# A change to a kernel

A Trainium2 kernel in raw Bass. Each change is traced through the code before it is run; then its result is given, and at the end why.

## The inputs

From the reference program:

~~~python
kernel_name = 'mk_xattn_ffn_d1_seqx_r2_c2380f'
_drawn_inputs = setup_inputs
def setup_inputs(seed: int=0):
    np.random.seed(seed)
    _w = jnp.asarray
    def _rec_inputs():
        import jax
        import jax.numpy as jnp
        _rk = jax.random.key(seed)
        x = -0.0003929 + 0.9999 * jax.random.normal(jax.random.fold_in(_rk, 1), (8, 512, 2048), jnp.float32)
        _lenS = 512 - jax.random.randint(jax.random.fold_in(_rk, 7), (8,), 0, max(1, 512 // 4) + 1, jnp.int32)
        _lenS2 = 512 - jax.random.randint(jax.random.fold_in(_rk, 8), (8,), 0, max(1, 512 // 4) + 1, jnp.int32)
        _ctx_4096P = jax.random.normal(jax.random.fold_in(_rk, 11), (8, 16, 2048), jnp.float32)
        _ctx_4096c = jax.random.dirichlet(jax.random.fold_in(_rk, 511), 0.3 * jnp.ones((16,), jnp.float32), (8, 512))
        _ctx_4096t = jnp.einsum('bsk,bkd->bsd', _ctx_4096c, _ctx_4096P)
        _ctx_4096t = _ctx_4096t * jax.lax.rsqrt(jnp.mean(jnp.square(_ctx_4096t)) + 1e-12) * 0.953939
        ctx_4096 = 2.81802e-05 + 1.00001 * (_ctx_4096t + 0.3 * jax.random.normal(jax.random.fold_in(_rk, 611), (8, 512, 2048), jnp.float32))
        return (x, ctx_4096)
    x, ctx_4096 = _rec_inputs()
    def _L0_xattn_setup():
        import jax, jax.numpy as jnp
        import numpy as np
        EMB_DIM = 256
        HEADS = 8
        key = jax.random.key(seed)
        kq, kk, kv = jax.random.split(key, 3)
        B, C, N = (8, EMB_DIM, 2048)
        q = jax.random.normal(kq, (B, C, N), dtype=jnp.float32)
        k = jax.random.normal(kk, (B, C, N), dtype=jnp.float32)
        v = jax.random.normal(kv, (B, C, N), dtype=jnp.float32)
        return {'q': q, 'k': k, 'v': v}
    _L0_xattn_all = _L0_xattn_setup()
    _L0_xattn_in = {k: v for k, v in _L0_xattn_all.items() if k in ()}
    del _L0_xattn_all
    def _L0_ffn_setup():
        import jax, jax.numpy as jnp
        import numpy as np
        LORA_SCALE = 16.0 / jnp.sqrt(16.0)
        TOP_K = 2
        key = jax.random.key(seed)
        k1, k2, k3, k4 = jax.random.split(key, 4)
        B_, S, D, O, E, R = (4, 1024, 2048, 2048, 4, 16)
        x = jax.random.normal(k1, (B_, S, D), dtype=jnp.float32)
        router_w = jax.random.normal(k2, (E, D), dtype=jnp.float32) * 0.02
        A = jax.random.normal(k3, (E, R, D), dtype=jnp.float32) * 0.02
        B = jax.random.normal(k4, (O,), dtype=jnp.float32)
        B = jax.random.normal(k4, (E, O, R), dtype=jnp.float32) * 0.02
        return {'x': x, 'router_w': router_w, 'A': A, 'B': B}
    _L0_ffn_all = _L0_ffn_setup()
    _L0_ffn_in = {k: v for k, v in _L0_ffn_all.items() if k in ('router_w', 'A', 'B')}
    del _L0_ffn_all
    return {'x': x, 'ctx_4096': ctx_4096, 'L0_ffn_router_w': _L0_ffn_in['router_w'], 'L0_ffn_A': _L0_ffn_in['A'], 'L0_ffn_B': _L0_ffn_in['B']}
def setup_inputs(seed=0):
    import zlib
    import numpy as np
    out = dict(_drawn_inputs(seed))
    spreads = {}
    factors = {}
    for name, (base, spread) in spreads.items():
        noise = np.random.default_rng([zlib.crc32(name.encode()), seed]).standard_normal(out[name].shape)
        drawn = base * np.exp(spread * noise) if base else spread * noise
        out[name] = jnp.asarray(drawn.astype(out[name].dtype))
    for name, factor in factors.items():
        out[name] = (out[name] * factor).astype(out[name].dtype)
    return out
~~~

## The kernel

This version passes the check below. Parts that the changes do not touch are left out, as marked.

~~~python
from contextlib import ExitStack
import concourse.bass as bass
from concourse import mybir
P = 128
ALU = mybir.AluOpType
ACT = mybir.ActivationFunctionType
AX = mybir.AxisListType
F32 = mybir.dt.float32
F32R = mybir.dt.float32r
BF16 = mybir.dt.bfloat16
EPS = 1e-5
LORA_SCALE = 4.0
G = 4
CH = 4
NCH = G * CH
DH = 64
E = 4
R = 16
ER = E * R
NQ = ER + E + 1
COL_SUM = ER + E
COL_SQ = 72
COL_BEATS = 74
COL_RANK = COL_BEATS + 2 * E * E
COL_GREC = COL_RANK + E
COL_GSCALE = COL_GREC + 2
COL_MID = COL_GSCALE + 2
VW = P + 2
C_IDENT = 0
C_ONES = P
C_ORDER = 2 * P
C_HALF = 2 * P + 2 * E * E
C_WIDTH = C_HALF + 2
def after(eng, sem, value):
    if value > 0:
        eng.wait_ge(sem, value)
def xattn_lora_moe_kernel(nc, x, xt, ctxt, wt, bt, consts, out):
    N = x.shape[-1]
    NT = x.shape[0] * x.shape[1] // P
    NP = NT // 2
    W = N // G
# ... lines 42 to 44 left out
    FIRST = -10
    LAST = 4 * NT + 20
    with ExitStack() as stack:
        def sb(name, shape, dt=F32):
            return stack.enter_context(nc.sbuf_tensor(name, shape, dt))
        def bank(name, shape=(P, 512)):
            return stack.enter_context(nc.psum_tensor(name, list(shape), F32))
        def sem(name):
            return stack.enter_context(nc.semaphore(name))
        ctx_sb = sb("ctx_sb", [P, 4, NCH // 2, VW, 2])
        ek_sb = sb("ek_sb", [P, 2, NCH, P])
        x_sb = sb("x_sb", [P, 4, N])
        y_sb = sb("y_sb", [P, 8, NCH, P])
        attnT = sb("attnT", [P, 4, W])
        sq_a = sb("sq_a", [P, 2, H2])
# ... lines 60 to 62 left out
        max_n = sb("max_n", [P, 2, P])
# ... lines 64 to 67 left out
        rz = sb("rz", [P, 2])
        bn_parts = sb("bn_parts", [P, 4, G, 6])
        bn_out = sb("bn_out", [P, 4, 2])
# ... lines 71 to 79 left out
        var2e = sb("var2e", [P, 2])
        rstd2 = sb("rstd2", [P, 2])
        logits = sb("logits", [P, 2, E])
        lmax = sb("lmax", [P, 2])
        below_max = sb("below_max", [P, 2, E])
        beats_m = sb("beats_m", [P, 2, E, 2 * E])
        gexp = sb("gexp", [P, 2, E])
        gsel = sb("gsel", [P, 2, E])
        gsum = sb("gsum", [P, 2])
        gates = sb("gates", [P, 2, E])
        mid = sb("mid", [P, 2, 2 * ER])
        midT = sb("midT", [P, 2, 2 * P], F32R)
        cst = sb("cst", [P, C_WIDTH])
        w_sb = sb("w_sb", [P, NCH, NQ])
        w_mean = sb("w_mean", [P, ER + E])
        b_hi = sb("b_hi", [P, N], F32R)
        b_lo = sb("b_lo", [P, N], F32R)
        ident = cst[:, C_IDENT:C_IDENT + P]
        ones = cst[:, C_ONES:C_ONES + P]
        order_mask = cst[:, C_ORDER:C_ORDER + 2 * E * E]
        minus_half = cst[:, C_HALF:C_HALF + 1]
        b_rows = sq_a[:].rearrange("p h n -> p (h n)")
        kv_ps = [bank("kv_ps0"), bank("kv_ps1")]
        raw_ps = [bank("raw_ps0", (P, 2, 256)), bank("raw_ps1", (P, 2, 256))]
        num_ps = bank("num_ps", (P, 2, 512))
        delta_ps = bank("delta_ps", (P, 2, 512))
        max_ps = delta_ps[:, 0, 0:P]
        ctx_landed = [sem(f"ctx_landed{i}") for i in range(4)]
        x_landed = [sem(f"x_landed{i}") for i in range(4)]
        y_landed = [sem(f"y_landed{i}") for i in range(8)]
        out_stored = [sem(f"out_stored{i}") for i in range(8)]
        last_stored = sem("last_stored")
        cst_landed = sem("cst_landed")
        w_landed = sem("w_landed")
        b_landed = sem("b_landed")
        maxT_done = sem("maxT_done")
        kmaxT_done = sem("kmaxT_done")
        kv_done = sem("kv_done")
        num_done = sem("num_done")
        raw_done = sem("raw_done")
        sq_done = sem("sq_done")
        sq_folded = sem("sq_folded")
        sq_summed = sem("sq_summed")
# ... lines 123 to 136 left out
        b_hi_made = sem("b_hi_made")
        max_made = sem("max_made")
        kmax_made = sem("kmax_made")
        bn_parts_made = sem("bn_parts_made")
        bn_made = sem("bn_made")
# ... lines 142 to 144 left out
        rz_made = sem("rz_made")
# ... lines 146 to 148 left out
        b_lo_made = sem("b_lo_made")
# ... lines 150 to 152 left out
        logits_made = sem("logits_made")
        lmax_made = sem("lmax_made")
# ... lines 155 to 159 left out
        gsum_made = sem("gsum_made")
        grec_made = sem("grec_made")
        gscale_made = sem("gscale_made")
# ... lines 163 to 172 left out
        rstd2_made = sem("rstd2_made")
        def tile_at(q, offset):
            t, g = divmod(q - offset, 4)
            return (t, g) if 0 <= t < NT else (None, g)
        def tile_in(q, offset):
            t, g = divmod(q - offset, 4)
            return t if g == 0 and 0 <= t < NT else None
        def pair_in(q, offset):
            p, r = divmod(q - offset, 8)
            return p if r == 0 and 0 <= p < NP else None
        def delta_at(q):
            p, i = divmod(q - 22, 8)
            return (p, i) if 0 <= p < NP else (None, i)
        def adds_until(q):
            return max(0, min((q - 22) // 2, 4 * NP))
        def chunks(g):
            return slice(g * CH, (g + 1) * CH)
        def cols(g):
            return slice(g * W, (g + 1) * W)
        def pair_slots(p):
            return slice(2 * (p % 4), 2 * (p % 4) + 2)
        block = stack.enter_context(nc.Block())
        @block.sync
        def _(sp):
            PIECES = 2
            CP = NCH // 2 // PIECES
            XW = N // PIECES
            YC = NCH // PIECES
            def load_ctx(t, k):
                c = slice(k * CP, (k + 1) * CP)
                sp.dma_start(ctx_sb[:, t % 4, c, :, :].rearrange("p a c b -> p a (c b)"),
                             ctxt[t][:, c, :, :].rearrange("p a c b -> p a (c b)")).then_inc(ctx_landed[t % 4], 16)
            def load_x(t, k):
                c = slice(k * XW, (k + 1) * XW)
                sp.dma_start(x_sb[:, t % 4, c], x_rows[t * P:(t + 1) * P, c]).then_inc(x_landed[t % 4], 16)
            def load_y(t, k):
                c = slice(k * YC, (k + 1) * YC)
                sp.dma_start(y_sb[:, t % 8, c, :], xt[t][:, c, :]).then_inc(y_landed[t % 8], 16)
            def store(t, k):
                c = slice(k * YC, (k + 1) * YC)
                sp.dma_start(out[t, :, c, :].rearrange("p j c -> p (j c)"),
                             y_sb[:, t % 8, c, :].rearrange("p j c -> p (j c)")).then_inc(out_stored[t % 8], 16)
            def store_last(i):
                c = slice(4 * i, 4 * i + 4)
                sp.dma_start(out[NT - 2:NT, :, c, :].rearrange("t p j c -> p t (j c)"),
                             y_sb[:, pair_slots(NP - 1), c, :].rearrange("p t j c -> p t (j c)")
                             ).then_inc(last_stored, 16)
            def whole(load, t):
                for k in range(PIECES):
                    load(t, k)
            def quarters_done(q, offset):
                return min(q - offset + 1, 4 * NT)
            sp.dma_start(cst[:], consts).then_inc(cst_landed, 16)
            whole(load_ctx, 0)
            whole(load_x, 0)
            whole(load_ctx, 1)
            sp.dma_start(w_sb[:], wt).then_inc(w_landed, 16)
            whole(load_x, 1)
            whole(load_ctx, 2)
            whole(load_y, 0)
            sp.dma_start(b_rows, bt).then_inc(b_landed, 16)
            whole(load_y, 1)
            whole(load_x, 2)
            whole(load_ctx, 3)
            STEP = 4 // PIECES
            for q in range(0, 4 * NT + 28, STEP):
                last = q + STEP - 1
                p, r = divmod(q - 26, 8)
                if 0 <= p < NP - 1:
                    t, k = 2 * p + r // STEP % 2, r // (2 * STEP)
                    after(sp, raw_done, quarters_done(q - 1, 8))
                    sp.wait_ge(out_made, 4 * p + 4 // PIECES * (k + 1))
                    store(t, k)
                t, r = divmod(q + 10, 4)
                if 3 <= t < NT:
                    after(sp, num_done, 4 * (t - 4) + r + STEP)
                    load_x(t, r // STEP)
                t, r = divmod(q, 4)
                if 2 <= t < NT:
                    after(sp, raw_done, quarters_done(q, 8))
                    if t >= 8:
                        sp.wait_ge(out_stored[t % 8], 16 * PIECES * (t // 8))
                    load_y(t, r // STEP)
                t, r = divmod(q + 16, 4)
                if t < NT:
                    sp.wait_ge(kv_done, 4 * (t - 4) + r + STEP)
                    load_ctx(t, r // STEP)
            for i in range(4):
                sp.wait_ge(out_made, 4 * (NP - 1) + i + 1)
                store_last(i)
            for k in range(8):
                uses = len(range(k, NT - 2, 8))
                sp.wait_ge(out_stored[k], 16 * PIECES * uses)
            sp.wait_ge(last_stored, 16 * 4)
        @block.gpsimd
        def _(pool):
            def shift(t, g):
                if t is None:
                    return
                if g == 0:
                    pool.wait_ge(row_made, t + 1)
                after(pool, kv_done, 4 * (t - 2) + g + 1)
                pool.tensor_tensor(ek_sb[:, t % 2, chunks(g), :].rearrange("p (a b) c -> p a b c", b=2),
                                   ctx_sb[:, t % 4, 2 * g:2 * g + 2, 1:P + 1, :].rearrange("p a c b -> p a b c"),
                                   kmax_row[:, t % 2, :].unsqueeze(1).unsqueeze(1).to_broadcast([P, 2, 2, P]),
                                   ALU.subtract).then_inc(shifted, 1)
            def add_x(t, g):
                if t is None:
                    return
                if g == 0:
                    pool.wait_ge(y_landed[t % 8], 32 * (t // 8 + 1))
                pool.wait_ge(attn_made, 4 * t + g + 1)
                y = y_sb[:, t % 8, chunks(g), :].rearrange("p j c -> p (j c)")
                pool.tensor_tensor(y, attnT[:, g, :], y, ALU.add).then_inc(x1_made, 1)
            def root1(t):
                if t is None:
                    return
                i = t % 4
                pool.wait_ge(var1e_made, t + 1)
                pool.tensor_tensor(rstd1[:, i:i + 1], var1e[:, i:i + 1], minus_half, ALU.pow).then_inc(rstd1_made, 1)
            def root2(p):
                if p is None:
                    return
                pool.wait_ge(negmean2_made, p + 1)
                pool.tensor_tensor(mean_sq[:], negmean2[:], negmean2[:], ALU.mult).then_inc(mean_sq_made, 1)
                pool.wait_ge(ex2_made, p + 1)
                pool.wait_ge(mean_sq_made, p + 1)
                pool.tensor_tensor(var2e[:], ex2[:], mean_sq[:], ALU.subtract).then_inc(var2e_made, 1)
                pool.wait_ge(var2e_made, p + 1)
                pool.tensor_tensor(rstd2[:], var2e[:], minus_half.to_broadcast([P, 2]),
                                   ALU.pow).then_inc(rstd2_made, 1)
            pool.memset(kv_sb[:], 0.0).then_inc(kv_zeroed, 1)
            pool.wait_ge(kv_zeroed, 1)
            for h in range(2):
                den = h * (DH + 1) + DH
                pool.memset(kv_sb[h * DH:(h + 1) * DH, :, den:den + 1], 1.0).then_inc(kv_ones_made, 1)
                pool.wait_ge(kv_ones_made, h + 1)
            pool.wait_ge(cst_landed, 16)
            for q in range(FIRST, LAST + 1, 2):
                root1(tile_in(q, 2))
                root2(pair_in(q, 18))
                for k in range(2):
                    shift(*tile_at(q + k, -2))
                    add_x(*tile_at(q + k, 6))
        @block.tensor
        def _(pe):
            def turn_max(t):
                if t is None:
                    return
                pe.wait_ge(max_made, 2 * t + 2)
                after(pe, out_made, adds_until(4 * t - 4))
                pe.transpose(max_ps, max_n[:, t % 2, :], ident).then_inc(maxT_done, 1)
            def spread_kmax(t):
                if t is None:
                    return
                pe.wait_ge(kmax_made, t + 1)
                after(pe, kv_copied, 2 * t - 2)
                pe.transpose(kv_ps[t % 2][:, P:2 * P], kmax[:, t % 2:t % 2 + 1].to_broadcast([P, P]),
                             ident).then_inc(kmaxT_done, 1)
            def kv(t, g):
                if t is None:
                    return
                if g == 0:
# ... lines 336 to 339 left out
                for j in range(g * CH, (g + 1) * CH):
                    for h in range(2):
                        d = slice(h * DH, (h + 1) * DH)
                        v = slice(h * (DH + 1), (h + 1) * (DH + 1))
                        mm = pe.matmul(kv_ps[t % 2][d, h:h + DH + 1], ek_sb[:, t % 2, j, d],
# ... lines 345 to 389 left out
            def sum_squares(t):
                if t is None:
                    return
                p, odd = divmod(t, 2)
                pe.wait_ge(sq_summed, t + 1)
                pe.matmul(raw_ps[p % 2][:, odd, COL_SQ:COL_SQ + 2], sq_sum[:, t % 2, :], ones[:, 0:2],
                          start=False, stop=True, skip_group_check=True).then_inc(sq_done, 1)
            def turn_mid(p):
                if p is None:
                    return
                pe.wait_ge(mid_made, 2 * p + 2)
                for d in range(2):
                    pe.transpose(raw_ps[p % 2][:, d, COL_MID:COL_MID + P], mid[:, d, :], ident).then_inc(midT_done, 1)
            def delta(p, i):
                if p is None:
                    return
                if i == 0:
                    pe.wait_ge(lo_made, p + 1)
                    if p == 0:
                        pe.wait_ge(b_hi_made, 1)
                        pe.wait_ge(b_lo_made, 4)
                if i % 2 == 0:
                    after(pe, out_made, 4 * p + i // 2)
# ... lines 413 to 419 left out
            def sum_w():
                pe.wait_ge(w_landed, 16)
                for j in range(NCH):
                    mm = pe.matmul(raw_ps[1][:, 0, 0:NQ], ones, w_sb[:, j, :], start=(j == 0), stop=(j == NCH - 1))
                mm.then_inc(w_summed, 1)
# ... lines 425 to 444 left out
        def _(act):
            def spread_row(t):
                if not 0 <= t < NT:
                    return
                act.wait_ge(kmaxT_done, t + 1)
                after(act, shifted, 4 * (t - 1))
                act.activation(kmax_row[:, t % 2, :], kv_ps[t % 2][:, P:2 * P], ACT.Copy).then_inc(row_made, 1)
            def sum_x(t):
                if not 0 <= t < NT or t % 2 == 0:
                    return
                act.wait_ge(x_landed[t % 4], 32 * (t // 4 + 1))
                after(act, x_squared, t // 2)
                act.activation(junk[:], x_sb[:, t % 4, :], ACT.Copy,
                               accum_out=x_sum[:, t % 4:t % 4 + 1]).then_inc(x_summed, 1)
            def square_x(t):
                if not 0 <= t < NT or t % 2 == 0:
                    return
                act.wait_ge(negmean1_made, t // 2 + 1)
                act.activation(junk[:], x_sb[:, t % 4, :], ACT.Square, bias=negmean1[:, t % 4:t % 4 + 1],
                               accum_out=x_sq[:, t % 4:t % 4 + 1]).then_inc(x_squared, 1)
            def keys(t, h):
                if not 0 <= t < NT:
                    return
                act.wait_ge(shifted, 4 * t + 2 * h + 2)
                k = ek_sb[:, t % 2, 8 * h:8 * h + 8, :].rearrange("p j c -> p (j c)")
                act.activation(k, k, ACT.Exp).then_inc(ek_made, 1)
            def queries(t, h):
                if not 0 <= t < NT:
                    return
                act.wait_ge(nbias1_made, t + 1)
                half = x_sb[:, t % 4, h * H2:(h + 1) * H2]
                act.activation(half, half, ACT.Exp, bias=nbias1[:, t % 4:t % 4 + 1],
                               scale=rstd1[:, t % 4:t % 4 + 1]).then_inc(q_made, 1)
            def square_x1(t, h):
                if not 0 <= t < NT:
                    return
                act.wait_ge(x1_made, 4 * t + 2 * h + 2)
                after(act, sq_folded, t if h else t - 1)
                if t == 0 and h == 0:
                    act.wait_ge(b_lo_made, 4)
                to = sq_b[:] if h else sq_a[:, t % 2, :]
                act.activation(to, y_sb[:, t % 8, 8 * h:8 * h + 8, :].rearrange("p j c -> p (j c)"),
                               ACT.Square).then_inc(sq_made, 1)
            def copy_kv(t):
                if not 0 <= t < NT:
                    return
                act.wait_ge(rz_made, 2 * t + 2)
                after(act, num_done, 4 * (t - 1))
                if t == 0:
                    act.wait_ge(kv_ones_made, 2)
                for h in range(2):
                    d = slice(h * DH, (h + 1) * DH)
                    act.activation(kv_sb[d, t % 2, h * (DH + 1):h * (DH + 1) + DH], kv_ps[t % 2][d, 1:DH + 1], ACT.Copy,
                                   scale=rz[d, t % 2:t % 2 + 1]).then_inc(kv_copied, 1)
            def copy_squares(t):
                if not 0 <= t < NT:
                    return
                act.wait_ge(sq_folded, t + 1)
                after(act, sq_done, t - 1)
                act.activation(sq_sum[:, t % 2, :], kv_ps[(t + 1) % 2][:, 2 * P:3 * P], ACT.Copy,
                               scale=1.0 / 32.0).then_inc(sq_summed, 1)
            def gate_exp(p):
                if p is None:
                    return
                act.wait_ge(rstd2_made, p + 1)
                act.wait_ge(below_made, p + 1)
                for d in range(2):
                    act.activation(gexp[:, d, :], below_max[:, d, :], ACT.Exp,
                                   scale=rstd2[:, d:d + 1]).then_inc(gexp_made, 1)
            def mid_high(p):
                if p is None:
                    return
                act.wait_ge(midT_done, 2 * p + 2)
                after(act, delta_done, 8 * (p - 1))
                act.activation(midT[:, p % 2, :].rearrange("p (d c) -> p d c", d=2),
                               raw_ps[p % 2][:, :, COL_MID:COL_MID + P], ACT.Copy).then_inc(hi_made, 1)
            act.wait_ge(cst_landed, 16)
            act.activation(junk[:, 0:P], ident, ACT.Exp).then_inc(tables_loaded, 1)
            act.wait_ge(tables_loaded, 1)
            for q in range(FIRST, LAST + 1, 2):
                T = q // 4
                if q % 4 == 0:
# ... lines 527 to 529 left out
                    spread_row(T + 1)
                    mid_high(pair_in(q, 20))
                    square_x1(T - 2, 0)
                    queries(T - 1, 0)
                    sum_x(T + 1)
                else:
                    keys(T, 1)
                    square_x1(T - 2, 1)
                    gate_exp(pair_in(q, 18))
                    queries(T - 1, 1)
                    square_x(T + 1)
                if q == 4:
                    act.wait_ge(w_summed, 1)
                    act.activation(w_mean[:], raw_ps[1][:, 0, 0:ER + E], ACT.Copy,
                                   scale=1.0 / N).then_inc(w_mean_made, 1)
                if q == 2:
                    act.wait_ge(b_landed, 16)
                    act.activation(b_hi[:], b_rows, ACT.Copy).then_inc(b_hi_made, 1)
        @block.vector
        def _(dve):
            def max_part(t, g):
                if t is None:
                    return
                if g == 0:
                    dve.wait_ge(ctx_landed[t % 4], 32 * (t // 4 + 1))
                    after(dve, maxT_done, t - 1)
                c = slice(g * 32, g * 32 + DH)
                dve.tensor_reduce(max_n[:, t % 2, c],
                                  ctx_sb[:, t % 4, :, 1 + g * 32:1 + DH + g * 32, :].rearrange("p a c b -> p c a b"),
                                  AX.XY, ALU.max).then_inc(max_made, 1)
            def max_whole(t):
                if t is None:
                    return
                dve.wait_ge(maxT_done, t + 1)
                after(dve, kmaxT_done, t - 1)
                dve.tensor_reduce(kmax[:, t % 2:t % 2 + 1], max_ps, AX.X, ALU.max).then_inc(kmax_made, 1)
            def bn_part(t, g):
                if t is None or t % 2:
                    return
                if g == 0:
                    dve.wait_ge(x_landed[t % 4], 32 * (t // 4 + 1))
                dve.bn_stats(bn_parts[:, t % 4, g, :], x_sb[:, t % 4, cols(g)]).then_inc(bn_parts_made, 1)
            def ln1_mean(t):
                if t is None or t % 2 == 0:
                    return
                dve.wait_ge(x_summed, t // 2 + 1)
                dve.tensor_scalar(negmean1[:, t % 4:t % 4 + 1], x_sum[:, t % 4:t % 4 + 1], -1.0 / N, None,
                                  ALU.mult).then_inc(negmean1_made, 1)
            def ln1_var(t):
                if t is None:
                    return
                i = t % 4
                if t % 2:
                    dve.wait_ge(x_squared, t // 2 + 1)
                    dve.tensor_scalar(var1e[:, i:i + 1], x_sq[:, i:i + 1], 1.0 / N, EPS, ALU.mult,
                                      ALU.add).then_inc(var1e_made, 1)
                else:
                    dve.wait_ge(bn_parts_made, 2 * t + 4)
                    dve.bn_aggr(bn_out[:, i, :], bn_parts[:, i, :, :].rearrange("p g s -> p (g s)")).then_inc(bn_made, 1)
                    dve.wait_ge(bn_made, t // 2 + 1)
                    dve.tensor_scalar(var1e[:, i:i + 1], bn_out[:, i, 1:2], EPS, None, ALU.add).then_inc(var1e_made, 1)
            def ln1_bias(t):
                if t is None:
                    return
                i = t % 4
                dve.wait_ge(rstd1_made, t + 1)
                if t % 2:
                    dve.tensor_scalar(nbias1[:, i:i + 1], negmean1[:, i:i + 1], rstd1[:, i:i + 1], None,
                                      ALU.mult).then_inc(nbias1_made, 1)
                else:
                    dve.tensor_scalar(nbias1[:, i:i + 1], bn_out[:, i, 0:1], rstd1[:, i:i + 1], -1.0, ALU.mult,
                                      ALU.mult).then_inc(nbias1_made, 1)
            def kv_recip(t):
                if t is None:
                    return
                dve.wait_ge(kv_done, 4 * t + 4)
                after(dve, kv_copied, 2 * t - 2)
                for h in range(2):
                    d = slice(h * DH, (h + 1) * DH)
                    den = h * (DH + 1)
                    dve.reciprocal(rz[d, t % 2:t % 2 + 1], kv_ps[t % 2][d, den:den + 1]).then_inc(rz_made, 1)
            heads = num_ps[:, :, 0:4 * (DH + 1)].rearrange("p b (k w) -> p b k w", w=DH + 1)
            def normalise(t, g):
                if t is None:
                    return
                dve.wait_ge(num_done, 4 * t + g + 1)
                dve.reciprocal(rden[:], heads[:, :, :, DH]).then_inc(rden_made, 1)
                dve.wait_ge(rden_made, 4 * t + g + 1)
                after(dve, x1_made, 4 * (t - 1) + g + 1)
                dve.tensor_tensor(attnT[:, g, :].rearrange("p (b k d) -> p b k d", b=2, d=DH),
                                  heads[:, :, :, 0:DH], rden[:].unsqueeze(3).to_broadcast([P, 2, CH, DH]),
                                  ALU.mult).then_inc(attn_made, 1)
            def add_delta(p, i):
                if p is None:
                    return
                dve.wait_ge(delta_done, 8 * p + i + 2)
                y = y_sb[:, pair_slots(p), 2 * i:2 * i + 4, :]
                dve.tensor_tensor(y, delta_ps[:].rearrange("p b (j t c) -> p t (b j) c", j=2, t=2), y,
                                  ALU.add).then_inc(out_made, 1)
            def gate_centre(p):
                raw = raw_ps[p % 2]
                dve.wait_ge(raw_done, 8 * p + 8)
                dve.wait_ge(sq_done, 2 * p + 2)
                dve.tensor_scalar(negmean2[:], raw[:, :, COL_SUM], -1.0 / N, None, ALU.mult).then_inc(negmean2_made, 1)
                dve.tensor_scalar(ex2[:], raw[:, :, COL_SQ], 1.0 / N, EPS, ALU.mult, ALU.add).then_inc(ex2_made, 1)
            def gate_logits(p):
                lg = raw_ps[p % 2][:, :, ER:ER + E]
                dve.wait_ge(raw_done, 8 * p + 8)
                dve.tensor_copy(logits[:], lg).then_inc(logits_made, 1)
                dve.tensor_reduce(lmax[:], lg, AX.X, ALU.max).then_inc(lmax_made, 1)
            def gate_below(p):
                dve.wait_ge(lmax_made, p + 1)
                dve.tensor_tensor(below_max[:], raw_ps[p % 2][:, :, ER:ER + E],
                                  lmax[:].unsqueeze(2).to_broadcast([P, 2, E]), ALU.subtract).then_inc(below_made, 1)
            def centre_weights():
                dve.wait_ge(w_mean_made, 1)
                w = w_sb[:, :, 0:ER + E]
                dve.tensor_tensor(w, w, w_mean[:].unsqueeze(1).to_broadcast([P, NCH, ER + E]),
                                  ALU.subtract).then_inc(w_centred, 1)
            def beats(p):
                return raw_ps[p % 2][:, :, COL_BEATS:COL_BEATS + 2 * E * E].rearrange("p t (i j) -> p t i j", i=E)
            def gate_beats(p, part):
                dve.wait_ge(logits_made, p + 1)
                them = raw_ps[p % 2][:, :, ER:ER + E].unsqueeze(2).to_broadcast([P, 2, E, E])
                it = logits[:].unsqueeze(3).to_broadcast([P, 2, E, E])
                dve.tensor_tensor(beats(p)[:, :, :, part * E:(part + 1) * E], them, it,
                                  ALU.is_ge if part else ALU.is_gt).then_inc(beats_made, 1)
            def gate_mask(p):
                dve.wait_ge(beats_made, 2 * p + 2)
                dve.tensor_tensor(beats_m[:].rearrange("p t i j -> p t (i j)"),
                                  raw_ps[p % 2][:, :, COL_BEATS:COL_BEATS + 2 * E * E],
                                  order_mask.unsqueeze(1).to_broadcast([P, 2, 2 * E * E]),
                                  ALU.mult).then_inc(beats_masked, 1)
            def rank(p):
                return raw_ps[p % 2][:, :, COL_RANK:COL_RANK + E]
            def gate_rank(p):
                dve.wait_ge(beats_masked, p + 1)
                dve.tensor_reduce(rank(p), beats_m[:], AX.X, ALU.add).then_inc(rank_made, 1)
            def gate_select(p):
                dve.wait_ge(rank_made, p + 1)
                dve.wait_ge(gexp_made, 2 * p + 2)
                dve.scalar_tensor_tensor(out=gsel[:], in0=rank(p), scalar=2.0, in1=gexp[:], op0=ALU.is_lt,
                                         op1=ALU.mult).then_inc(gsel_made, 1)
            def gate_sum(p):
                dve.wait_ge(gsel_made, p + 1)
                dve.tensor_reduce(gsum[:], gsel[:], AX.X, ALU.add).then_inc(gsum_made, 1)
            def gate_scale(p):
                grec = raw_ps[p % 2][:, :, COL_GREC]
                gscale = raw_ps[p % 2][:, :, COL_GSCALE]
                dve.wait_ge(gsum_made, p + 1)
                dve.reciprocal(grec, gsum[:]).then_inc(grec_made, 1)
                dve.wait_ge(grec_made, p + 1)
                dve.scalar_tensor_tensor(out=gscale, in0=grec, scalar=LORA_SCALE, in1=rstd2[:], op0=ALU.mult,
                                         op1=ALU.mult).then_inc(gscale_made, 1)
                dve.wait_ge(gscale_made, p + 1)
                dve.tensor_tensor(gates[:], gscale.unsqueeze(2).to_broadcast([P, 2, E]), gsel[:],
                                  ALU.mult).then_inc(gates_made, 1)
            def gate_mid(p):
                dve.wait_ge(gates_made, p + 1)
                after(dve, midT_done, 2 * p)
                for d in range(2):
                    dve.tensor_tensor(
                        mid[:, d, :].rearrange("p (k e r) -> p k e r", k=2, e=E),
                        raw_ps[p % 2][:, d, 0:ER].rearrange("p (e r) -> p e r", e=E).unsqueeze(1)
                        .to_broadcast([P, 2, E, R]),
                        gates[:, d, :].unsqueeze(1).unsqueeze(3).to_broadcast([P, 2, E, R]),
                        ALU.mult).then_inc(mid_made, 1)
            def mid_low(p):
                if p is None:
                    return
                dve.wait_ge(hi_made, p + 1)
                rows = slice(ER, 2 * ER)
                low = midT[rows, p % 2, :].rearrange("p (d c) -> p d c", d=2)
                dve.tensor_tensor(low, raw_ps[p % 2][rows, :, COL_MID:COL_MID + P], low.bitcast(F32),
                                  ALU.subtract).then_inc(lo_made, 1)
            for q in range(FIRST, LAST + 1, 2):
                a, b = pair_in(q, 16), pair_in(q, 18)
                kv_recip(tile_in(q, 4))
                max_whole(tile_in(q, -4))
                ln1_mean(tile_in(q, -2))
                normalise(*tile_at(q, 6))
                add_delta(*delta_at(q))
                normalise(*tile_at(q + 1, 6))
                mid_low(pair_in(q, 20))
                if a is not None:
                    gate_centre(a)
                if b is not None:
                    gate_rank(b)
                max_part(*tile_at(q, -8))
                if a is not None:
                    gate_logits(a)
                    gate_below(a)
                    gate_beats(a, 0)
                    gate_beats(a, 1)
                    gate_mask(a)
                if b is not None:
                    gate_select(b)
                    gate_sum(b)
                    gate_scale(b)
                    gate_mid(b)
                for k in range(2):
                    bn_part(*tile_at(q + k, -4))
                ln1_var(tile_in(q, 0))
                ln1_bias(tile_in(q, 2))
                if q == 6:
                    centre_weights()
                if q == 4:
                    dve.wait_ge(b_hi_made, 1)
                    for g in range(4):
                        dve.tensor_tensor(b_lo[:, cols(g)], b_rows[:, cols(g)], b_hi[:, cols(g)].bitcast(F32),
                                          ALU.subtract).then_inc(b_lo_made, 1)
_INS = ["x", "ctx_4096", "L0_ffn_router_w", "L0_ffn_A", "L0_ffn_B"]
def _layout(x, ctx, router_w, A, B):
    import numpy as np
    nb, c, n = x.shape
    nt = nb * c // P
    def turned(a):
        return np.asarray(a).reshape(nt, P, NCH, P).transpose(0, 3, 2, 1)
    ctxt = np.ones((nt, P, NCH // 2, VW, 2), np.float32)
    ctxt[..., 1:P + 1, :] = turned(ctx).reshape(nt, P, NCH // 2, 2, P).transpose(0, 1, 2, 4, 3)
    wt = np.ones((P, NCH, NQ), np.float32)
    wt[..., 0:ER] = np.asarray(A).reshape(ER, NCH, P).transpose(2, 1, 0)
    wt[..., ER:ER + E] = np.asarray(router_w).reshape(E, NCH, P).transpose(2, 1, 0)
    b = np.asarray(B).transpose(0, 2, 1).reshape(ER, n)
    bt = np.concatenate([b, b], axis=0)
    consts = np.zeros((P, C_WIDTH), np.float32)
    consts[:, C_IDENT:C_IDENT + P] = np.eye(P, dtype=np.float32)
# ... lines 757 to 764 left out
def kernel(**inputs):
# ... lines 766 to 772 left out
    for name, a in laid.items():
        a = np.ascontiguousarray(a)
        arrays[f"in_{name}_dram"] = a
        args.append(nc.dram_tensor(f"in_{name}_dram", a.shape, _mybir.dt.from_np(a.dtype), kind="ExternalInput").ap())
    shape = laid["xt"].shape
    args.append(nc.dram_tensor("out_0_dram", shape, _mybir.dt.float32, kind="ExternalOutput").ap())
# ... lines 779 to 783 left out
~~~

## The check

Each version is built for the chip and then run in the instruction-level simulator with its race detector on. The run must end, and the outputs must be finite and agree with the reference within bounds. A version can fail by a data race, a semaphore race, a deadlock, NaN or inf, wrong values, a read of memory that it has not written, or a refusal by the build. The simulator fills memory that was never written with NaN and refuses most reads of bytes that still belong to an earlier tile.

## Change 1, to the kernel above

~~~diff
--- before.py
+++ after.py
@@ -98,7 +98,7 @@
         ones = cst[:, C_ONES:C_ONES + P]
         order_mask = cst[:, C_ORDER:C_ORDER + 2 * E * E]
         minus_half = cst[:, C_HALF:C_HALF + 1]
-        b_rows = sq_a[:].rearrange("p h n -> p (h n)")
+        b_rows = y_sb[:, 7, :, :].rearrange("p j c -> p (j c)")
         kv_ps = [bank("kv_ps0"), bank("kv_ps1")]
         raw_ps = [bank("raw_ps0", (P, 2, 256)), bank("raw_ps1", (P, 2, 256))]
         num_ps = bank("num_ps", (P, 2, 512))
@@ -226,14 +226,14 @@
             whole(load_ctx, 0)
             whole(load_x, 0)
             whole(load_ctx, 1)
-            sp.dma_start(w_sb[:], wt).then_inc(w_landed, 16)
             whole(load_x, 1)
             whole(load_ctx, 2)
+            sp.dma_start(w_sb[:], wt).then_inc(w_landed, 16)
             whole(load_y, 0)
-            sp.dma_start(b_rows, bt).then_inc(b_landed, 16)
-            whole(load_y, 1)
             whole(load_x, 2)
             whole(load_ctx, 3)
+            whole(load_y, 1)
+            sp.dma_start(b_rows, bt).then_inc(b_landed, 16)
             STEP = 4 // PIECES
             for q in range(0, 4 * NT + 28, STEP):
                 last = q + STEP - 1
@@ -250,6 +250,8 @@
                 t, r = divmod(q, 4)
                 if 2 <= t < NT:
                     after(sp, raw_done, quarters_done(q, 8))
+                    if t == 7:
+                        sp.wait_ge(b_lo_made, 4)
                     if t >= 8:
                         sp.wait_ge(out_stored[t % 8], 16 * PIECES * (t // 8))
                     load_y(t, r // STEP)
@@ -309,17 +311,18 @@
                 pool.wait_ge(kv_ones_made, h + 1)
             pool.wait_ge(cst_landed, 16)
             for q in range(FIRST, LAST + 1, 2):
+                shift(*tile_at(q, -2))
+                add_x(*tile_at(q, 6))
+                root2(pair_in(q, 18))
+                shift(*tile_at(q + 1, -2))
                 root1(tile_in(q, 2))
-                root2(pair_in(q, 18))
-                for k in range(2):
-                    shift(*tile_at(q + k, -2))
-                    add_x(*tile_at(q + k, 6))
+                add_x(*tile_at(q + 1, 6))
         @block.tensor
         def _(pe):
             def turn_max(t):
                 if t is None:
                     return
-                pe.wait_ge(max_made, 2 * t + 2)
+                pe.wait_ge(max_made, 4 * t + 4)
                 after(pe, out_made, adds_until(4 * t - 4))
                 pe.transpose(max_ps, max_n[:, t % 2, :], ident).then_inc(maxT_done, 1)
             def spread_kmax(t):
@@ -480,8 +483,6 @@
                     return
                 act.wait_ge(x1_made, 4 * t + 2 * h + 2)
                 after(act, sq_folded, t if h else t - 1)
-                if t == 0 and h == 0:
-                    act.wait_ge(b_lo_made, 4)
                 to = sq_b[:] if h else sq_a[:, t % 2, :]
                 act.activation(to, y_sb[:, t % 8, 8 * h:8 * h + 8, :].rearrange("p j c -> p (j c)"),
                                ACT.Square).then_inc(sq_made, 1)
@@ -542,21 +543,21 @@
                     act.wait_ge(w_summed, 1)
                     act.activation(w_mean[:], raw_ps[1][:, 0, 0:ER + E], ACT.Copy,
                                    scale=1.0 / N).then_inc(w_mean_made, 1)
-                if q == 2:
+                if q == 8:
                     act.wait_ge(b_landed, 16)
                     act.activation(b_hi[:], b_rows, ACT.Copy).then_inc(b_hi_made, 1)
         @block.vector
         def _(dve):
-            def max_part(t, g):
+            def max_part(t, g, width=P // 4):
                 if t is None:
                     return
                 if g == 0:
                     dve.wait_ge(ctx_landed[t % 4], 32 * (t // 4 + 1))
                     after(dve, maxT_done, t - 1)
-                c = slice(g * 32, g * 32 + DH)
-                dve.tensor_reduce(max_n[:, t % 2, c],
-                                  ctx_sb[:, t % 4, :, 1 + g * 32:1 + DH + g * 32, :].rearrange("p a c b -> p c a b"),
-                                  AX.XY, ALU.max).then_inc(max_made, 1)
+                at = g * P // 4
+                dve.tensor_reduce(max_n[:, t % 2, at:at + width],
+                                  ctx_sb[:, t % 4, :, 1 + at:1 + at + width, :].rearrange("p a c b -> p c a b"),
+                                  AX.XY, ALU.max).then_inc(max_made, width // 32)
             def max_whole(t):
                 if t is None:
                     return
@@ -575,6 +576,12 @@
                 dve.wait_ge(x_summed, t // 2 + 1)
                 dve.tensor_scalar(negmean1[:, t % 4:t % 4 + 1], x_sum[:, t % 4:t % 4 + 1], -1.0 / N, None,
                                   ALU.mult).then_inc(negmean1_made, 1)
+            def ln1_aggr(t):
+                if t is None or t % 2:
+                    return
+                dve.wait_ge(bn_parts_made, 2 * t + 4)
+                dve.bn_aggr(bn_out[:, t % 4, :],
+                            bn_parts[:, t % 4, :, :].rearrange("p g s -> p (g s)")).then_inc(bn_made, 1)
             def ln1_var(t):
                 if t is None:
                     return
@@ -584,8 +591,6 @@
                     dve.tensor_scalar(var1e[:, i:i + 1], x_sq[:, i:i + 1], 1.0 / N, EPS, ALU.mult,
                                       ALU.add).then_inc(var1e_made, 1)
                 else:
-                    dve.wait_ge(bn_parts_made, 2 * t + 4)
-                    dve.bn_aggr(bn_out[:, i, :], bn_parts[:, i, :, :].rearrange("p g s -> p (g s)")).then_inc(bn_made, 1)
                     dve.wait_ge(bn_made, t // 2 + 1)
                     dve.tensor_scalar(var1e[:, i:i + 1], bn_out[:, i, 1:2], EPS, None, ALU.add).then_inc(var1e_made, 1)
             def ln1_bias(t):
@@ -599,21 +604,23 @@
                 else:
                     dve.tensor_scalar(nbias1[:, i:i + 1], bn_out[:, i, 0:1], rstd1[:, i:i + 1], -1.0, ALU.mult,
                                       ALU.mult).then_inc(nbias1_made, 1)
-            def kv_recip(t):
+            def kv_recip(t, h):
                 if t is None:
                     return
                 dve.wait_ge(kv_done, 4 * t + 4)
                 after(dve, kv_copied, 2 * t - 2)
-                for h in range(2):
-                    d = slice(h * DH, (h + 1) * DH)
-                    den = h * (DH + 1)
-                    dve.reciprocal(rz[d, t % 2:t % 2 + 1], kv_ps[t % 2][d, den:den + 1]).then_inc(rz_made, 1)
+                d = slice(h * DH, (h + 1) * DH)
+                den = h * (DH + 1)
+                dve.reciprocal(rz[d, t % 2:t % 2 + 1], kv_ps[t % 2][d, den:den + 1]).then_inc(rz_made, 1)
             heads = num_ps[:, :, 0:4 * (DH + 1)].rearrange("p b (k w) -> p b k w", w=DH + 1)
-            def normalise(t, g):
+            def invert(t, g):
                 if t is None:
                     return
                 dve.wait_ge(num_done, 4 * t + g + 1)
                 dve.reciprocal(rden[:], heads[:, :, :, DH]).then_inc(rden_made, 1)
+            def normalise(t, g):
+                if t is None:
+                    return
                 dve.wait_ge(rden_made, 4 * t + g + 1)
                 after(dve, x1_made, 4 * (t - 1) + g + 1)
                 dve.tensor_tensor(attnT[:, g, :].rearrange("p (b k d) -> p b k d", b=2, d=DH),
@@ -633,10 +640,11 @@
                 dve.tensor_scalar(negmean2[:], raw[:, :, COL_SUM], -1.0 / N, None, ALU.mult).then_inc(negmean2_made, 1)
                 dve.tensor_scalar(ex2[:], raw[:, :, COL_SQ], 1.0 / N, EPS, ALU.mult, ALU.add).then_inc(ex2_made, 1)
             def gate_logits(p):
-                lg = raw_ps[p % 2][:, :, ER:ER + E]
                 dve.wait_ge(raw_done, 8 * p + 8)
-                dve.tensor_copy(logits[:], lg).then_inc(logits_made, 1)
-                dve.tensor_reduce(lmax[:], lg, AX.X, ALU.max).then_inc(lmax_made, 1)
+                dve.wait_ge(sq_done, 2 * p + 2)
+                dve.tensor_copy(logits[:], raw_ps[p % 2][:, :, ER:ER + E]).then_inc(logits_made, 1)
+            def gate_max(p):
+                dve.tensor_reduce(lmax[:], raw_ps[p % 2][:, :, ER:ER + E], AX.X, ALU.max).then_inc(lmax_made, 1)
             def gate_below(p):
                 dve.wait_ge(lmax_made, p + 1)
                 dve.tensor_tensor(below_max[:], raw_ps[p % 2][:, :, ER:ER + E],
@@ -673,14 +681,16 @@
             def gate_sum(p):
                 dve.wait_ge(gsel_made, p + 1)
                 dve.tensor_reduce(gsum[:], gsel[:], AX.X, ALU.add).then_inc(gsum_made, 1)
+            def gate_recip(p):
+                dve.wait_ge(gsum_made, p + 1)
+                dve.reciprocal(raw_ps[p % 2][:, :, COL_GREC], gsum[:]).then_inc(grec_made, 1)
             def gate_scale(p):
-                grec = raw_ps[p % 2][:, :, COL_GREC]
+                dve.wait_ge(grec_made, p + 1)
+                dve.scalar_tensor_tensor(out=raw_ps[p % 2][:, :, COL_GSCALE], in0=raw_ps[p % 2][:, :, COL_GREC],
+                                         scalar=LORA_SCALE, in1=rstd2[:], op0=ALU.mult,
+                                         op1=ALU.mult).then_inc(gscale_made, 1)
+            def gate_gates(p):
                 gscale = raw_ps[p % 2][:, :, COL_GSCALE]
-                dve.wait_ge(gsum_made, p + 1)
-                dve.reciprocal(grec, gsum[:]).then_inc(grec_made, 1)
-                dve.wait_ge(grec_made, p + 1)
-                dve.scalar_tensor_tensor(out=gscale, in0=grec, scalar=LORA_SCALE, in1=rstd2[:], op0=ALU.mult,
-                                         op1=ALU.mult).then_inc(gscale_made, 1)
                 dve.wait_ge(gscale_made, p + 1)
                 dve.tensor_tensor(gates[:], gscale.unsqueeze(2).to_broadcast([P, 2, E]), gsel[:],
                                   ALU.mult).then_inc(gates_made, 1)
@@ -703,39 +713,54 @@
                 dve.tensor_tensor(low, raw_ps[p % 2][rows, :, COL_MID:COL_MID + P], low.bitcast(F32),
                                   ALU.subtract).then_inc(lo_made, 1)
             for q in range(FIRST, LAST + 1, 2):
-                a, b = pair_in(q, 16), pair_in(q, 18)
-                kv_recip(tile_in(q, 4))
+                a, b, c = pair_in(q, 16), pair_in(q, 18), pair_in(q, 20)
+                kv_recip(tile_in(q, 4), 0)
+                if c is not None:
+                    gate_gates(c)
+                kv_recip(tile_in(q, 4), 1)
+                if c is not None:
+                    gate_mid(c)
                 max_whole(tile_in(q, -4))
-                ln1_mean(tile_in(q, -2))
+                invert(*tile_at(q, 6))
+                if b is not None:
+                    gate_rank(b)
+                ln1_bias(tile_in(q, 4))
                 normalise(*tile_at(q, 6))
                 add_delta(*delta_at(q))
+                invert(*tile_at(q + 1, 6))
+                if a is not None:
+                    gate_logits(a)
+                    gate_max(a)
+                if b is not None:
+                    gate_select(b)
+                ln1_mean(tile_in(q, -2))
                 normalise(*tile_at(q + 1, 6))
-                mid_low(pair_in(q, 20))
+                mid_low(c)
+                ln1_aggr(tile_in(q, 0))
                 if a is not None:
                     gate_centre(a)
-                if b is not None:
-                    gate_rank(b)
-                max_part(*tile_at(q, -8))
-                if a is not None:
-                    gate_logits(a)
                     gate_below(a)
                     gate_beats(a, 0)
                     gate_beats(a, 1)
+                if b is not None:
+                    gate_sum(b)
+                    max_part(*tile_at(q, -8))
+                    gate_recip(b)
+                    max_part(*tile_at(q + 1, -8))
+                    gate_scale(b)
+                else:
+                    max_part(*tile_at(q, -8), P // 2)
+                if a is not None:
                     gate_mask(a)
-                if b is not None:
-                    gate_select(b)
-                    gate_sum(b)
-                    gate_scale(b)
-                    gate_mid(b)
                 for k in range(2):
                     bn_part(*tile_at(q + k, -4))
                 ln1_var(tile_in(q, 0))
-                ln1_bias(tile_in(q, 2))
                 if q == 6:
                     centre_weights()
-                if q == 4:
-                    dve.wait_ge(b_hi_made, 1)
-                    for g in range(4):
+                if q in (10, 12):
+                    if q == 10:
+                        dve.wait_ge(b_hi_made, 1)
+                    for g in (q - 10, q - 9):
                         dve.tensor_tensor(b_lo[:, cols(g)], b_rows[:, cols(g)], b_hi[:, cols(g)].bitcast(F32),
                                           ALU.subtract).then_inc(b_lo_made, 1)
 _INS = ["x", "ctx_4096", "L0_ffn_router_w", "L0_ffn_A", "L0_ffn_B"]
~~~

### Trace

1. Hunks.
- `b_rows` moves from `sq_a` to `y_sb` slot 7.
- SP prologue reordered; the B load goes last.
- SP waits `b_lo_made >= 4` before loading y tile 7.
- Pool loop reordered.
- `turn_max` waits `max_made >= 4t+4`.
- ACT drops the `b_lo_made` wait in `square_x1`; the `b_hi` copy moves to q=8.
- `max_part` gains `width`, increments `max_made` by `width // 32`.
- `bn_aggr` becomes `ln1_aggr`; `kv_recip` is split by head; `invert` is split from `normalise`.
- `gate_logits` gains an `sq_done` wait; `gate_max`, `gate_recip`, `gate_gates` are split out.
- DVE loop reordered; `gate_gates` and `gate_mid` move to offset 20, `ln1_bias` to offset 4, `b_lo` to q=10, 12.
The bodies of `delta`, `numerator`, `project`, `fold_squares`, the PE loop and the head of the ACT q%4==0 branch are left out.

2. `b_rows`. NT=32, N=2048; slot 7 holds 16×128=2048 fp32, matching `b_hi`. The DMA writes it, ACT reads after `b_landed >= 16`, DVE reads after `b_hi_made >= 1`. Both pieces of `load_y(7)` (q=28, 30) follow `b_lo_made >= 4`, which implies both readers finished. `sq_a` no longer holds B, so the dropped wait in `square_x1` protected nothing that remains. All prologue loads keep their own semaphores and counts.

3. `max_part`. Tile t is at q=4t-8 (g=0) and 4t-6 (g=2). b exists at q=8p+18, which is g=2 of t=2p+6. Ordinary step: width 64, columns 0:64 or 64:128, +2. Step with b: g=2 columns 64:96, g=3 columns 96:128, +1 each. Every tile totals 4, so `4t+4` matches: tile 0 gives 4, tile 6 gives 28, tile 31 gives 128. Coverage of `max_n` is complete. An increment of 2 departs from the habit of 1 for compute semaphores; the Trainium skill does not say that the build refuses it.

4. Pool order. `root1(t)` at q=4t+2 needs `ln1_var(t)`, DVE q=4t: earlier. `ln1_bias(t)` at DVE q=4t+4 needs that `root1`: earlier. ACT `queries(T-1, 0)` at q=4T needs `ln1_bias(T-1)` in the same DVE step, which stands behind `kv_recip`, `gate_gates`, `gate_mid`, `max_whole`, `invert`. These wait on PE work; `invert` at q=4T needs numerator (T-2, g=2), whose queries ran at ACT q=4T-4 and 4T-2. No printed cycle here. `root2(p)` at q=8p+18 needs `gate_centre` at 8p+16; `gate_select` at 8p+18 needs `gate_exp`, ACT 8p+18, which needs `root2` and `gate_below`: all reachable. Pool's `add_x` at the head of that step needs the first `normalise`, which precedes `gate_select`.

5. Does moving `gate_mid` to q=8p+20 close a cycle? The chain is `gate_mid` → `turn_mid` (`mid_made >= 2p+2`) → `mid_high` (ACT q=8p+20) → `mid_low` (DVE q=8p+20, later in the step). For p=0, q=20, DVE order: `kv_recip(4,0)` waits `kv_done >= 20`, then `gate_gates(0)`, `kv_recip(4,1)`, `gate_mid(0)`. If PE issues `turn_mid(0)` ahead of `kv(4,3)`, PE waits on `mid_made` while DVE waits on `kv_done`: a deadlock. `keys(4,1)` runs at ACT q=18, so `kv(4,2..3)` fall near q=18 to 19, while `turn_mid` could not run before the end of DVE q=18. The PE loop is not printed, so its order stays open; the printed offsets fit `kv` first. ACT now blocks in `mid_high` at q=20 before `square_x1(3,0)` and `queries(4,0)`; DVE instructions ahead of `gate_mid` need none of those.

6. B timing. `delta(0,0)` waits `b_lo_made >= 4`, made at DVE q=12, well before q=22. `b_hi` at ACT q=8 depends only on the unconditional prologue DMA. SP's new wait at q=28 is met by then.

7. Same-engine hazards on DVE, given the warning in the Trainium skill page "VectorE: DVE Perf Modes" that back-to-back read-after-write needs a semaphore. `rden`: `normalise` waits `rden_made`. `gate_recip` waits `gsum_made`, `gate_scale` waits `grec_made`, `gate_gates` waits `gscale_made`, `ln1_var` waits `bn_made >= t//2+1`, `gate_below` waits `lmax_made`. `gate_max` reads PSUM right behind the `raw_done` wait of `gate_logits`. Each read has its wait. Does `invert(q+1)` overwrite `rden` while `normalise(q)` reads it? `num_ps` is single, so `num_done >= 4t+g+2` must follow that `normalise`; `add_delta` stands between or is absent, the same distance as before the change. Every PSUM-reading op takes one PSUM tensor input.

8. Cross-pair reuse. `rstd2`: read by `gate_scale(p)` at q=8p+18; `root2(p+1)` waits `negmean2_made >= p+2`, made at DVE 8p+24 after waits on `gscale_made`. `gsel` is read by `gate_gates(p)`, rewritten at 8p+26, after `gate_mid` waited `gates_made`. `below_max(p+1)` is written after `gate_select(p)` waited `gexp_made >= 2p+2`. `mid`: `after(dve, midT_done, 2p)` is kept. `rstd1` slot t%4: `ln1_bias(t)` at 4t+4, rewritten by `root1(t+4)` after `var1e_made >= t+5`, made at 4t+16. `negmean2`, `ex2`: rewritten after `gate_select(p)`, which follows `root2(p)` through `gexp_made`. All ordered.

9. PSUM banks; the Trainium skill page "PSUM — Partial Sum Buffer" forbids two engines in one bank and quadrant at once. `raw_ps[p%2]` is one bank. PE's `sum_squares` writes it; `gate_logits` is now the first DVE reader and carries `sq_done >= 2p+2`. Can that wait be met earlier in step 16? It needs `copy_squares(1)` in ACT's left-out lines or earlier; DVE work newly behind it is the second `normalise` (tile 2, g=3), `ln1_mean`. `square_x1(1,1)` ran at ACT q=14, needing only q=12 work. `ln1_mean(t)` at 4t-2 feeds `square_x` at 4t-2, in steps not holding a. PE projection of tile 1 needs `add_x` from q=12. No printed cycle. `turn_mid` writes the bank after `mid_made`, the last DVE access before; `mid_low` follows `hi_made`.

10. `kv_ps[t%2]`: DVE `kv_recip(t)` at q=4t+4 reads it; `copy_kv` waits `rz_made >= 2t+2`, two increments per tile as before. `copy_squares(t-1)` reads bank t%2, but at about q=4t+8, after `copy_kv(t)` on ACT. The second reciprocal is delayed only by `gate_gates`, and ACT's readers stay behind `rz_made`. `max_ps` shares `delta_ps` bank 0: `turn_max` keeps `adds_until`, and `max_whole` still precedes `add_delta` within its step.

11. Weighing. No printed line yields a certain fault: counts agree, B's new home is fenced, each split op keeps its wait. The riskiest new access is the y tile 7 load over `b_rows`, closed by `sp.wait_ge(b_lo_made, 4)`. Open possibilities, in order: a cycle through the unseen PE order of `turn_mid` against `kv`, then a race that leaned on an ordering the old DVE sequence implied. The forecast is a pass.

Verdict before the run: it passes the check (chance of passing: 60 in 100).

### Result

The version passed the check. It also gave the right result on a Trainium2 chip.

## Why change 1 passed

A near version failed with a data race:

~~~text
PsumBankConflict: PSUM bank conflict (core 0): DVE READ(raw_ps0) and the earlier PE WRITE(raw_ps0) both use PSUM bank 2, partitions 0-31, and nothing orders them: the earlier instruction is PE instruction #337 and engine DVE is only synchronized with PE instructions through #336.
Prior Instruction I-1820 :  PE Matmult wait:S[sq_summed]>=2 out=[dt.float32@raw_ps0_set+328:[[512, 128], [1, 2]]] in=[dt.float32@cst_set+128:[[290, 128], [1, 2]], dt.float32@sq_sum_set+128:[[256, 128], [1, 128]]] start_tensor_calc=False stop_tensor_calc=True tile_size=(128, 128) tile_position=(0, 0)  update:S[sq_done]++1
[cut]
~~~

From that version to this one:

~~~diff
--- before.py
+++ after.py
@@ -642,4 +642,5 @@
             def gate_logits(p):
                 dve.wait_ge(raw_done, 8 * p + 8)
+                dve.wait_ge(sq_done, 2 * p + 2)
                 dve.tensor_copy(logits[:], raw_ps[p % 2][:, :, ER:ER + E]).then_inc(logits_made, 1)
             def gate_max(p):
@@ -722,16 +723,13 @@
                 max_whole(tile_in(q, -4))
                 invert(*tile_at(q, 6))
-                if a is not None:
-                    gate_logits(a)
                 if b is not None:
                     gate_rank(b)
                 ln1_bias(tile_in(q, 4))
                 normalise(*tile_at(q, 6))
-                if a is not None:
-                    gate_max(a)
                 add_delta(*delta_at(q))
                 invert(*tile_at(q + 1, 6))
                 if a is not None:
-                    gate_below(a)
+                    gate_logits(a)
+                    gate_max(a)
                 if b is not None:
                     gate_select(b)
@@ -742,4 +740,5 @@
                 if a is not None:
                     gate_centre(a)
+                    gate_below(a)
                     gate_beats(a, 0)
                     gate_beats(a, 1)
~~~

The easiest place to break was `raw_ps[p % 2]`, one PSUM bank that PE writes and DVE reads. Before the change, `gate_centre` was the first DVE reader of that bank in the step with `a`, and its `dve.wait_ge(sq_done, 2 * p + 2)` covered every later DVE read of the bank, `gate_logits` included. The change puts `gate_logits` and `gate_max` ahead of `gate_centre`, so that cover is gone, and the new line `dve.wait_ge(sq_done, 2 * p + 2)` in `gate_logits` replaces it.

The near version had only the `raw_done` wait there. Its message names PE write I-1820, which waits `sq_summed >= 2`: `sum_squares(1)`, at offset 328 = 256 + `COL_SQ` (72) of `raw_ps0`. The DVE read is cut from the message; it is likely the `tensor_copy` of `gate_logits(0)`. That copy reads columns 64:68 and the matmul writes 72:74, so no byte is shared. The rule decides by bank: the Trainium skill page "PSUM — Partial Sum Buffer" states that two engines in one bank and quadrant collide even at different addresses, and the message agrees.

The near version also placed these reads earlier in the step; no run shown here has the added wait at that earlier place.

The trace in hindsight. Step 9 decided it: it saw `gate_logits` become the first DVE reader of the bank and found the `sq_done` wait. In step 7 the clause "the same distance as before the change" recounts as true: before, `add_delta` was followed by `normalise`, whose first instruction was the reciprocal into `rden`. No step that the verdict rests on is false. Steps 5, 9 and 10 rested on left-out lines: the PE order of `turn_mid` against `kv`, and the place of `copy_squares` on ACT. Step 7 assumed the unseen wait in `numerator`. The pass settles the cycle doubt and shows that the build accepts the increment of 2 on `max_made`.

To carry over. When engine instructions that read a PSUM bank are reordered, find which one now reads first and check that a wait at or before it covers every earlier PE write to that bank, also writes to other columns. A wait inherited from an instruction that used to run earlier is lost in the move.
